# A change to a kernel

A Trainium2 kernel in raw Bass. Each change is traced through the code before it is run; then its result is given, and at the end why.

## The inputs

The reference program's inputs, by name, type and shape:

~~~text
x: float32 [50000, 128]
src: int32 [50000]
dst: int32 [50000]
edge_type_3: int32 [50000]
edge_type_8: int32 [50000]
L0_gnn_Wq: float32 [256, 128]
L0_gnn_bq: float32 [256]
L0_gnn_Wk: float32 [256, 128]
L0_gnn_bk: float32 [256]
L0_gnn_Wv: float32 [256, 128]
L0_gnn_bv: float32 [256]
L0_gnn_edge_emb: float32 [3, 256]
L0_gnn_Wo: float32 [128, 256]
L0_gnn_bo: float32 [128]
L1_gnn_weight: float32 [8, 128, 128]
L1_gnn_self_loop_weight: float32 [128, 128]
L1_gnn_bias: float32 [128]
~~~

## The kernel

This version passes the check below. Parts that the changes do not touch are left out, as marked.

~~~python
import concourse.bass as bass
from concourse import mybir
from contextlib import ExitStack
F32 = mybir.dt.float32
I32 = mybir.dt.int32
ALU = mybir.AluOpType
ACT = mybir.ActivationFunctionType
AX = mybir.AxisListType
P = 128
D = 128
H = 8
DH = 32
HID = H * DH
N = 50000
E = 50000
T3 = 3
R = 8
J = 4
BF16 = mybir.dt.bfloat16
NT = 7
NB = -(-E // (P * J))
COLS = NB * J
ROWS = NB * P * J
EG = 4
G = P // EG
TOK = EG * H
NN = ROWS // (P * NT)
SPLIT = 3
EPS = 1e-5
SCALE = float(DH) ** -0.5
def is_past(b, k):
    return not isinstance(b, int) or b >= k
def exists(b, n=NB):
    return not isinstance(b, int) or 0 <= b < n
def counts(eng, *values):
# ... lines 36 to 41 stand in the diff
    with ctx:
        def sb(name, shape, dt=F32):
            return ctx.enter_context(nc.sbuf_tensor(name, shape, dt))
        def sem(name):
            return ctx.enter_context(nc.semaphore(name))
# ... lines 47 to 52 stand in the diff
        rel_no = sb("rel_no", [P, R], I32)
        part_no = sb("part_no", [P, 1], I32)
        part_f = sb("part_f", [P, 1])
        minus_half = sb("minus_half", [P, 2 * NT])
# ... lines 57 to 67 left out
        TR = SPLIT * T3
# ... lines 69 to 77 left out
        b_self = sb("b_self", [P, D])
        raw = sb("raw", [P, 4, COLS], I32)
        gather_idx = sb("gather_idx", [P, NB, 2 * J], I32)
# ... lines 81 to 88 stand in the diff
        rstd = sb("rstd", [P, 2 * NT])
        nbias = sb("nbias", [P, 2 * NT])
        hg = sb("hg", [P, 2 * J, D])
# ... lines 92 to 106 left out
        vT = sb("vT", [P, G * TOK])
        m_strip = sb("m_strip", [P, H, P])
# ... lines 109 to 114 stand in the diff
        count = sb("count", [P, J])
        moved = sb("moved", [P, J])
        s_keys = sb("s_keys", [P, NB, J])
# ... lines 118 to 126 left out
        ps_a = psum[:, 0:1024]
        ps_b = psum[:, 1024:2048]
        ps_c = psum[:, 2048:3072]
        ps_d = psum[:, 3072:3584]
        ps_e = psum[:, 3584:4096]
# ... lines 132 to 135 left out
        loaded = sem("loaded")
        pads_ready = sem("pads_ready")
        const_pool = sem("const_pool")
# ... lines 139 to 141 left out
        x1_set = sem("x1_set")
        prep = sem("prep")
# ... lines 144 to 155 stand in the diff
        hTd_ready = sem("hTd_ready")
        q_psum = sem("q_psum")
# ... lines 158 to 167 left out
        aT_ready = sem("aT_ready")
        m_psum = sem("m_psum")
# ... lines 170 to 175 stand in the diff
        earlier_ready = sem("earlier_ready")
        count_ready = sem("count_ready")
# ... lines 178 to 180 left out
        o_psum = sem("o_psum")
        o_ready = sem("o_ready")
# ... lines 183 to 196 stand in the diff
        nself = sem("nself")
        nself_out = [sem(f"nself_out{u}") for u in range(2)]
# ... lines 199 to 204 stand in the diff
        rows2_psum = sem("rows2_psum")
        y_psum = sem("y_psum")
# ... lines 207 to 224 left out
        n_x = [piece(big[0], NT * u, NT) for u in range(4)]
        n_h = [piece(big[1], NT * u, NT) for u in range(2)]
        n_out = [piece(big[1], NT * (2 + u), NT) for u in range(2)]
# ... lines 228 to 233 stand in the diff
        r_key = [mx[:, 0:J], den[:, 0:J]]
        r_sum = [summed[:], m_dense[:, 0]]
        r_picked = [own_sc, a_tok, q_tok, v_tok]
# ... lines 237 to 259 stand in the diff
                    sp.wait_ge(o_psum, b)
                sp.wait_ge(m_ready, now)
                for j in range(J):
                    for q in range(4):
                        sp.dma_start(m_dense[DH * q:DH * (q + 1), :, j, :],
                                     m_strip[DH * j:DH * (j + 1), q::4, :]).then_inc(m_moved, 16)
# ... lines 266 to 282 stand in the diff
            sp.wait_ge(added, 16 * J * NB)
# ... lines 284 to 290 left out
            def fin_load(n, u, parts, first):
                if not first:
                    sp.wait_ge(fin_done, n - 1)
                sp.dma_start(f_x[u][0:parts], node_part(x1, n, parts)).then_inc(fin_in[u], 16)
                sp.dma_start(f_agg[u][0:parts], node_part(agg, n, parts)).then_inc(fin_in[u], 16)
            def node_part(t, n, parts):
                return t[bass.ds(n * (P * J), parts * J), :].rearrange("(p k) d -> p k d", k=J)
            def fin_store(n, u, parts):
                sp.wait_ge(fin_done, n + 1)
                sp.dma_start(node_part(out, n, parts), f_out[u][0:parts]).then_inc(fin_out[u], 16)
# ... lines 301 to 314 left out
            for u in range(2):
                sp.wait_ge(fin_out[u], 16 * (NB // 2))
        @block.gpsimd
        def _(pool):
            nc.gpsimd.iota(dump[:], [[0, COLS]], base=N, channel_multiplier=1).then_inc(const_pool, 1)
            nc.gpsimd.iota(col_less_row[:], [[1, P]], base=0, channel_multiplier=-1).then_inc(const_pool, 1)
            nc.gpsimd.iota(edge_of_row[:], [[0, EG]], base=0, channel_multiplier=1).then_inc(const_pool, 1)
            nc.gpsimd.iota(edge_no[:], [[1, EG]], base=0, channel_multiplier=0).then_inc(const_pool, 1)
            nc.gpsimd.iota(rel_no[:], [[1, R]], base=0, channel_multiplier=0).then_inc(const_pool, 1)
# ... lines 324 to 349 stand in the diff
                if is_past(b, 1) or j > 0:
                    pool.wait_ge(added, before)
                nc.gpsimd.indirect_dma_start(
# ... lines 353 to 366 stand in the diff
                    gather(i + 2, (0, 1))
                if add:
                    scatter(i - 3, 2)
                if fetch:
                    gather(i + 2, (2, 3))
                if add:
# ... lines 373 to 405 stand in the diff
                now, before = counts(pool, b + 1, b - 1)
                pool.wait_ge(const_pool, CONSTS)
                pool.wait_ge(g2idx, now)
                if is_past(b, 2):
                    pool.wait_ge(rT_psum, before)
            def scatter2(b, u, j):
                before, = counts(pool, 16 * (J * b + j))
                pool.wait_ge(const_pool, CONSTS)
                if is_past(b, 1) or j > 0:
                    pool.wait_ge(added2, before)
                nc.gpsimd.indirect_dma_start(
                    agg, bass.IndirectOffsetOnAxis(ap=r_idx[u][:, j:j + 1], axis=0),
                    r_sum[u][:, j, :], None, compute_op=ALU.add).then_inc(added2, 16)
            def body2(b, u):
# ... lines 420 to 430 left out
                if exists(b + 2):
# ... lines 432 to 438 stand in the diff
                for j in range(J):
                    gather2(u, u, j)
            with pool.Fori(0, NB - 3, 2) as b:
# ... lines 442 to 446 left out
        def _(dve):
            prep_n = [0]
            def then(ins):
                prep_n[0] += 1
                ins.then_inc(prep, 1)
                dve.wait_ge(prep, prep_n[0])
            nc.vector.memset(zeros[:], 0.0)
            dve.wait_ge(const_pool, CONSTS)
# ... lines 455 to 460 stand in the diff
            then(nc.vector.tensor_scalar(edge_of_row[:], edge_of_row[:], EG - 1, None, ALU.bitwise_and))
# ... lines 462 to 467 stand in the diff
            for s in range(2):
                key = by_batch(raw[:, s, :])
                tab = (src_tab, dst_tab)[s]
                nc.vector.scalar_tensor_tensor(gather_idx[:, :, J * s:J * (s + 1)], key, float(N), key,
                                               ALU.is_lt, ALU.mult)
# ... lines 473 to 478 stand in the diff
                then(nc.vector.tensor_scalar(split_mask[0:rows, 2:3], part_f[0:rows], float(2 * n), None, ALU.is_ge))
                then(nc.vector.tensor_tensor(split_mask[0:rows, 1:2], split_mask[0:rows, 3:4], split_mask[0:rows, 2:3],
                                             ALU.subtract))
                then(nc.vector.tensor_scalar(split_mask[0:rows, 0:1], part_f[0:rows], float(n), None, ALU.is_lt))
            def split(full, parts, rows, part, rest):
                then(nc.vector.tensor_copy(part, full))
                then(nc.vector.tensor_scalar(parts, part, split_mask[0:rows, 0:1], None, ALU.mult))
                last = full
                for n in (1, 2):
# ... lines 488 to 491 left out
                    last = rest
# ... lines 493 to 496 left out
            then(nc.vector.scalar_tensor_tensor(type_of_row[0:TR], type_of_row[0:TR], -float(T3), part_f[0:TR],
                                                ALU.mult, ALU.add))
            dve.wait_ge(type_psum, 1)
            then(nc.vector.tensor_tensor(type_f[:, 0, :], ps_d[0:TR, 0:D], bo3[:], ALU.add))
# ... lines 501 to 526 stand in the diff
                own = own_edge[:].unsqueeze(1).to_broadcast([P, G * H, EG])
                dve.wait_ge(s_psum, b + 1)
                nc.vector.tensor_tensor(ov, sv, own, ALU.mult).then_inc(soft, 1)
            def softmax(b):
# ... lines 531 to 534 left out
                nc.vector.tensor_reduce(sc[:].rearrange("p g h -> p (g h)"), ov, AX.X, ALU.add).then_inc(soft, 1)
# ... lines 536 to 542 left out
                nc.vector.tensor_reduce(den[:], ex[:], AX.X, ALU.add).then_inc(soft, 1)
# ... lines 544 to 549 left out
                nc.vector.tensor_tensor(av, pr[:].rearrange("p g h -> p (g h)").unsqueeze(2).to_broadcast([P, G * H, EG]),
                                        own, ALU.mult).then_inc(soft, 1)
# ... lines 552 to 562 left out
            def stage_edges(b):
# ... lines 564 to 569 stand in the diff
                dve.wait_ge(rows_psum, b + 1)
                if is_past(b, 1):
                    dve.wait_ge(sum_psum, b)
                nc.vector.tensor_tensor(same[:], ps_a[:, 0:512].rearrange("p (j e) -> p j e", j=J),
                                        edge_f[:, 0:J].unsqueeze(2).to_broadcast([P, J, P]), ALU.is_equal
# ... lines 575 to 583 left out
                nc.vector.tensor_reduce(count[:], earlier[:], AX.X, ALU.add).then_inc(count_ready, 1)
# ... lines 585 to 588 left out
                nc.vector.tensor_tensor(s_keys[:, bass.ds(b, 1), :].rearrange("p b j -> p (b j)"), moved[:],
                                        edge_f[:, 0:J], ALU.add).then_inc(key_kept, 1)
            def scatter_rows(b):
# ... lines 592 to 594 left out
                nc.vector.tensor_copy(s_idx[:], s_keys[:, bass.ds(b, 1), :].rearrange("p b j -> p (b j)")
                                      ).then_inc(sidx_ready, 1)
# ... lines 597 to 612 stand in the diff
                    repeats(i - 2)
# ... lines 614 to 650 stand in the diff
                    dve.wait_ge(nself_out[v], n * 8 - 8 * v)
                nc.vector.tensor_tensor(n_out[v], n_self_ps(v), b_self[:].unsqueeze(1).to_broadcast([P, NT, D]),
# ... lines 653 to 663 stand in the diff
                for u in range(4):
                    node_body(n + u, u)
            for n in range(NN, NN + 3):
                node_body(n, n % 4)
            def gather2_rows(b, u):
                if is_past(b, 2):
                    dve.wait_ge(gathered2[u], 16 * J * (b // 2) if isinstance(b, int) else b * 32 - 32 * u)
# ... lines 671 to 673 left out
            def rel_stage(b, u):
# ... lines 675 to 680 stand in the diff
                dve.wait_ge(edge2, b + 1)
                nc.vector.tensor_tensor(hot[u], r_edge[u][:, 2 * J:3 * J].unsqueeze(2).to_broadcast([P, J, R]),
# ... lines 683 to 691 left out
                nc.vector.tensor_tensor(earlier[:], r_same[u][:], lower[:].unsqueeze(1).to_broadcast([P, J, P]),
                                        ALU.mult).then_inc(earlier2, 1)
                dve.wait_ge(earlier2, b + 1)
                nc.vector.tensor_reduce(count[:], earlier[:], AX.X, ALU.add).then_inc(count2, 1)
# ... lines 696 to 749 left out
            def fin(n, u, parts):
# ... lines 751 to 753 left out
                nc.vector.scalar_tensor_tensor(f_out[u][0:parts], f_agg[u][0:parts], 0.0, f_x[u][0:parts],
                                               ALU.max, ALU.add).then_inc(fin_done, 1)
# ... lines 756 to 760 left out
            fin(NB - 2, 0, P)
# ... lines 762 to 767 stand in the diff
            act.dma_start(wo[:], woT.rearrange("(a p) o -> p a o", p=P)).then_inc(loaded, 16)
            act.dma_start(emb[:], embT.rearrange("(a p) t -> p a t", p=P)).then_inc(loaded, 16)
            act.dma_start(bo3[:], bo.rearrange("(a d) -> a d", a=1).to_broadcast([TR, D])).then_inc(loaded, 16)
            act.dma_start(w_rel[:], wrel.rearrange("r d o -> d r o")).then_inc(loaded, 16)
            act.dma_start(w_self[:], wself).then_inc(loaded, 16)
# ... lines 773 to 785 stand in the diff
                    act.wait_ge(added, 16 * J * b)
                nc.scalar.copy(summed[:].rearrange("p j d -> p (j d)"), ps_e[:]).then_inc(sum_ready, 1)
            def exponent(b):
                act.wait_ge(soft, 8 * b + 4)
                nc.scalar.activation(ex[:], cen[:], ACT.Exp, scale=SCALE).then_inc(ex_ready, 1)
# ... lines 791 to 796 left out
            def turned(b):
                act.wait_ge(hT_psum_s, b + 1)
                nc.scalar.copy(hTs[:], ps_d[:]).then_inc(hTs_ready, 1)
                act.wait_ge(hT_psum_d, b + 1)
                nc.scalar.copy(hTd[:], ps_e[:]).then_inc(hTd_ready, 1)
# ... lines 802 to 818 left out
            def edge_out(b):
                act.wait_ge(o_psum, b + 1)
                if is_past(b, 1):
                    act.wait_ge(sum_psum, b)
# ... lines 823 to 844 stand in the diff
            for i in range(3):
# ... lines 846 to 848 left out
            for i in range(NB - 1, NB + 2):
                body(i)
# ... lines 851 to 864 stand in the diff
                        act.wait_ge(nself_psum, n - 2)
                    nc.scalar.copy(n_T[1 - v][:, 0:NT * P], n_T_ps(1 - v)).then_inc(nT_ready, 1)
# ... lines 867 to 872 left out
            def rel_turned(b, u):
# ... lines 874 to 876 left out
                nc.scalar.copy(r_T[u][:], ps_d[:]).then_inc(rT_ready, 1)
# ... lines 878 to 896 left out
        def _(pe):
            pe.wait_ge(loaded, 16 * LOADS)
            pe.wait_ge(const_ready, 1)
            for a in range(2):
                last = nc.tensor.matmul(ps_d[0:TR, 0:D], emb[:, a, :], wo[:, a, :], start=(a == 0), stop=(a == 1))
# ... lines 902 to 908 stand in the diff
                    last = nc.tensor.transpose(ps_d[:, P * j:P * (j + 1)], hg[:, j, :], ident[:])
                last.then_inc(hT_psum_s, 1)
                if is_past(b, 4):
                    pe.wait_ge(sum_ready, b - 3)
                for j in range(J):
                    last = nc.tensor.transpose(ps_e[:, P * j:P * (j + 1)], hg[:, J + j, :], ident[:])
                last.then_inc(hT_psum_d, 1)
            def projection(dest, n, w, cols, done):
                for half in range(2):
# ... lines 918 to 920 left out
                    for h in range(4 * half, 4 * half + 4):
                        for s in range(4):
                            last = nc.tensor.matmul(dest[DH * s:DH * (s + 1), P * h:P * (h + 1)],
# ... lines 924 to 936 left out
            def values(b):
                turned = hTd[:].rearrange("d (j n c e) -> d c n j e", j=J, c=4, e=EG)
                pe.wait_ge(q_ready, b + 1)
                projection(ps_c, 2, wv, lambda c: turned[:, c], v_psum)
            def scores(b):
                now, before = counts(pe, b + 1, b - 2)
# ... lines 943 to 945 left out
                pe.wait_ge(q_ready, now)
                if is_past(b, 3):
                    pe.wait_ge(hot_ready, before)
                for g in range(G):
                    c = g % 4
                    last = nc.tensor.matmul(ps_a[TOK * c:TOK * (c + 1), P * (g // 4):P * (g // 4 + 1)],
                                            q_tok[:, TOK * g:TOK * (g + 1)],
                                            k_blk[:, g].rearrange("p j t -> p (j t)"), start=True, stop=True)
                last.then_inc(s_psum, 1)
            def messages(b):
                turned_all, now = counts(pe, 4 * (b + 1), b + 1)
                pe.wait_ge(const_ready, 1)
                pe.wait_ge(aT_ready, turned_all)
                pe.wait_ge(vT_ready, now)
                for n in range(G):
                    g8, j = n // J, n % J
                    last = nc.tensor.matmul(ps_b[DH * j:DH * (j + 1), P * g8:P * (g8 + 1)],
# ... lines 963 to 979 stand in the diff
                pe.wait_ge(hot_ready, b + 1)
                for j in range(J):
# ... lines 982 to 984 left out
                    last = nc.tensor.matmul(o, type_hot[:, P * j:P * (j + 1)], type_out[:], start=False, stop=True)
                last.then_inc(o_psum, 1)
            def tile_sums(b):
                pe.wait_ge(o_ready, b + 1)
                pe.wait_ge(same_ready, b + 1)
                for j in range(J):
                    last = nc.tensor.matmul(ps_e[:, P * j:P * (j + 1)], same[:, j, :], out_e[:, j, :],
                                            start=True, stop=True)
                last.then_inc(sum_psum, 1)
# ... lines 994 to 1003 stand in the diff
                    keys(i + 1)
# ... lines 1005 to 1013 stand in the diff
            values(0)
# ... lines 1015 to 1018 left out
            for i in range(NB - 1, NB + 2):
                body(i)
# ... lines 1021 to 1027 stand in the diff
                        last = nc.tensor.transpose(n_T_ps(v)[:, P * k:P * (k + 1)], n_h[v][:, k, :], ident[:])
                    last.then_inc(nT_psum, 1)
                if exists(n - 1, NN):
# ... lines 1031 to 1033 left out
                    for k in range(NT):
                        last = nc.tensor.matmul(n_self_ps(1 - v)[:, k, :], n_T[1 - v][:, P * k:P * (k + 1)], w_self[:],
                                                start=True, stop=True)
                    last.then_inc(nself_psum, 1)
# ... lines 1038 to 1043 left out
            def rel_turn(b, u):
                pe.wait_ge(gathered2[u], 16 * J * (b // 2 + 1) if isinstance(b, int) else b * 32 + 64 - 32 * u)
# ... lines 1046 to 1060 stand in the diff
                    pe.wait_ge(rT_ready, b + 1)
                for j in js:
# ... lines 1063 to 1065 left out
                    for a in range(2):
                        last = nc.tensor.matmul(y[:, 512 * a:512 * (a + 1)], r_T[u][:, P * j:P * (j + 1)],
                                                w_rel[:, 4 * a:4 * (a + 1), :].rearrange("p r o -> p (r o)"),
                                                start=True, stop=True)
                    last.then_inc(y_psum, 1)
            def rel_sums(b, u):
# ... lines 1072 to 1075 left out
                for j in range(J):
                    last = nc.tensor.matmul(ps_c[:, P * j:P * (j + 1)], r_same[u][:, j, :], r_sel[u][:, j, :],
# ... lines 1078 to 1098 left out
def kernel(**inputs):
# ... lines 1100 to 1103 left out
    def turned(name):
        return np.ascontiguousarray(np.asarray(inputs[name]).T)
# ... lines 1106 to 1126 left out
~~~

## The check

Each version is built for the chip and then run in the instruction-level simulator with its race detector on. The run must end, and the outputs must be finite and agree with the reference within bounds. A version can fail by a data race, a semaphore race, a deadlock, NaN or inf, wrong values, a read of memory that it has not written, or a refusal by the build. The simulator fills memory that was never written with NaN and refuses most reads of bytes that still belong to an earlier tile.

## Change 1, to the kernel above

~~~diff
--- before.py
+++ after.py
@@ -36,6 +36,7 @@
     return [v if isinstance(v, int) else eng.to_reg(v) for v in values]
 def build(nc, x, src, dst, et3, et8, wqT, bqR, wkT, bkR, wvT, bvR, embT, woT, bo, wrel, wself, bias1, out):
     x1 = nc.dram_tensor("x1", (ROWS, D), F32, kind="Internal").ap()
+    h1 = nc.dram_tensor("h1", (ROWS, D), F32, kind="Internal").ap()
     h2 = nc.dram_tensor("h2", (ROWS, D), F32, kind="Internal").ap()
     agg = nc.dram_tensor("agg", (ROWS, D), F32, kind="Internal").ap()
     ctx = ExitStack()
@@ -47,6 +48,7 @@
         ident = sb("ident", [P, P])
         lower = sb("lower", [P, P])
         col_less_row = sb("col_less_row", [P, P], I32)
+        ident_b = sb("ident_b", [P, P], BF16)
         own_edge = sb("own_edge", [P, EG])
         edge_of_row = sb("edge_of_row", [P, EG], I32)
         edge_no = sb("edge_no", [P, EG], I32)
@@ -81,8 +83,10 @@
         dump = sb("dump", [P, COLS], I32)
         src_tab = sb("src_tab", [P, NB, 3 * J])
         dst_tab = sb("dst_tab", [P, NB, 3 * J])
+        src_parts = sb("src_parts", [P, NB, 3 * J], BF16)
+        dst_parts = sb("dst_parts", [P, NB, 3 * J], BF16)
+        key_bits = sb("key_bits", [P, COLS], I32)
         g_idx = sb("g_idx", [P, 2 * J], I32)
-        xg = sb("xg", [P, 2 * J, D])
         stats = sb("stats", [P, 2 * NT, 6])
         mv = sb("mv", [P, 2 * NT, 2])
         var_e = sb("var_e", [P, 2 * NT])
@@ -109,6 +113,8 @@
         m_dense = sb("m_dense", [P, 2, J, P])
         edge_f = sb("edge_f", [P, 3 * J])
         edge_f2 = sb("edge_f2", [P, 3 * J])
+        edge_p = sb("edge_p", [P, 3 * J], BF16)
+        edge_p2 = sb("edge_p2", [P, 3 * J], BF16)
         same = sb("same", [P, J, P])
         same_b = sb("same_b", [P, J, P])
         earlier = sb("earlier", [P, J, P])
@@ -144,12 +150,6 @@
         block = ctx.enter_context(nc.Block())
         gidx_ready = sem("gidx_ready")
         gathered = sem("gathered")
-        stats_done = sem("stats_done")
-        mv_done = sem("mv_done")
-        var_ready = sem("var_ready")
-        rstd_ready = sem("rstd_ready")
-        nbias_ready = sem("nbias_ready")
-        h_ready = sem("h_ready")
         hT_psum_s = sem("hT_psum_s")
         hT_psum_d = sem("hT_psum_d")
         hTs_ready = sem("hTs_ready")
@@ -170,6 +170,7 @@
         m_ready = sem("m_ready")
         m_moved = sem("m_moved")
         edge_ready = sem("edge_ready")
+        parts_ready = sem("parts_ready")
         rows_psum = sem("rows_psum")
         same_ready = sem("same_ready")
         hot_ready = sem("hot_ready")
@@ -183,14 +184,20 @@
         sum_psum = sem("sum_psum")
         sum_ready = sem("sum_ready")
         added = sem("added")
-        node_in = [sem(f"node_in{u}") for u in range(4)]
-        nstats = sem("nstats")
-        nmv = sem("nmv")
-        nvar = sem("nvar")
-        nrstd = sem("nrstd")
-        nbias_n = sem("nbias_n")
-        nh = sem("nh")
-        nh_out = [sem(f"nh_out{u}") for u in range(2)]
+        class NodeSems:
+            def __init__(self, name):
+                self.loaded = [sem(f"{name}_loaded{u}") for u in range(4)]
+                self.stats = sem(f"{name}_stats")
+                self.mv = sem(f"{name}_mv")
+                self.var = sem(f"{name}_var")
+                self.rstd = sem(f"{name}_rstd")
+                self.bias = sem(f"{name}_bias")
+                self.h = sem(f"{name}_h")
+                self.h_out = [sem(f"{name}_h_out{u}") for u in range(2)]
+        first = NodeSems("first")
+        tail_loaded = sem("tail_loaded")
+        x1_out = [sem(f"x1_out{u}") for u in range(4)]
+        second = NodeSems("second")
         nT_psum = sem("nT_psum")
         nT_ready = sem("nT_ready")
         nself_psum = sem("nself_psum")
@@ -199,6 +206,7 @@
         g2idx = sem("g2idx")
         gathered2 = [sem(f"gathered2_{u}") for u in range(2)]
         edge2 = sem("edge2")
+        parts2 = sem("parts2")
         hot2 = sem("hot2")
         rT_psum = sem("rT_psum")
         rT_ready = sem("rT_ready")
@@ -228,6 +236,7 @@
         n_T = [q_tok, v_tok]
         r_T = [hTs, hTd]
         r_edge = [edge_f, edge_f2]
+        r_parts = [edge_p, edge_p2]
         r_same = [same, same_b]
         r_sel = [out_e, out_b]
         r_idx = [s_idx, s_idx_b]
@@ -237,23 +246,55 @@
         f_x = [piece(big[0], J * u, J) for u in range(2)]
         f_agg = [piece(big[0], J * (2 + u), J) for u in range(2)]
         f_out = [piece(big[1], J * u, J) for u in range(2)]
+        TAIL = (N - (NN - 1) * P * NT) // NT
+        TAIL_ROWS = N - (NN - 1) * P * NT - TAIL * NT
         LOADS = 24
-        PREP_STEPS = 31
+        PREP_STEPS = 35
         CONSTS = 8
         @block.sync
         def _(sp):
-            sp.dma_start(x1[0:N, :].rearrange("(a b) d -> a (b d)", a=80),
-                         x.rearrange("(a b) d -> a (b d)", a=80)).then_inc(x1_set, 16)
+            def node_rows(t, n):
+                return t[bass.ds(n * (P * NT), P * NT), :].rearrange("(p k) d -> p k d", k=NT)
             sp.wait_ge(pads_ready, 1)
-            whole = E // COLS
-            for i, t in enumerate((src, dst, et3, et8)):
-                full = t[0:whole * COLS].rearrange("(p c) -> p c", c=COLS)
-                sp.dma_start(raw[0:112, i, :], full[0:112, :]).then_inc(loaded, 16)
-                sp.dma_start(raw[112:whole, i, :], full[112:whole, :]).then_inc(loaded, 16)
-                sp.dma_start(raw[whole:whole + 1, i, 0:E - whole * COLS],
-                             t[whole * COLS:E].rearrange("(a c) -> a c", a=1)).then_inc(loaded, 16)
             sp.dma_start(x1[N:N + P, :], zeros[:]).then_inc(x1_set, 16)
             sp.dma_start(x1[N + P:ROWS, :], zeros[0:ROWS - N - P, :]).then_inc(x1_set, 16)
+            def load_x(n, u):
+                free, copied = counts(sp, NT * (n - 3), n * 4 - 4 * u)
+                if is_past(n, 4):
+                    sp.wait_ge(first.h, free)
+                    sp.wait_ge(x1_out[u], copied)
+                if isinstance(n, int) and n == NN - 1:
+                    sp.dma_start(n_x[u][TAIL:TAIL + 1, 0:TAIL_ROWS], x[N - TAIL_ROWS:N, :].rearrange(
+                        "(p k) d -> p k d", p=1)).then_inc(tail_loaded, 16)
+                    sp.wait_ge(tail_loaded, 16)
+                    sp.dma_start(n_x[u][0:TAIL], x[n * P * NT:n * P * NT + TAIL * NT, :].rearrange(
+                        "(p k) d -> p k d", k=NT)).then_inc(first.loaded[u], 16)
+                else:
+                    sp.dma_start(n_x[u], node_rows(x, n)).then_inc(first.loaded[u], 16)
+            def store_x(n, u):
+                if isinstance(n, int) and n == NN - 1:
+                    sp.dma_start(x1[n * P * NT:n * P * NT + TAIL * NT, :].rearrange(
+                        "(p k) d -> p k d", k=NT), n_x[u][0:TAIL]).then_inc(x1_out[u], 16)
+                    sp.dma_start(x1[N - TAIL_ROWS:N, :].rearrange(
+                        "(p k) d -> p k d", p=1), n_x[u][TAIL:TAIL + 1, 0:TAIL_ROWS]).then_inc(x1_out[u], 16)
+                else:
+                    sp.dma_start(node_rows(x1, n), n_x[u]).then_inc(x1_out[u], 16)
+            def first_body(n, u):
+                arrived, normal = counts(sp, (n - 2) * 4 + 16 - 4 * ((u + 2) % 4), NT * (n - 1))
+                if exists(n, NN):
+                    load_x(n, u)
+                if exists(n - 2, NN):
+                    sp.wait_ge(first.loaded[(u + 2) % 4], arrived)
+                    store_x(n - 2, (u + 2) % 4)
+                    sp.wait_ge(first.h, normal)
+                    sp.dma_start(node_rows(h1, n - 2), n_h[u % 2]).then_inc(first.h_out[u % 2], 16)
+            for n in range(4):
+                first_body(n, n)
+            with sp.Fori(4, NN - 7, 4) as n:
+                for u in range(4):
+                    first_body(n + u, u)
+            for n in range(NN - 4, NN + 2):
+                first_body(n, n % 4)
             def move_messages(b):
                 now, = counts(sp, b + 1)
                 if is_past(b, 1):
@@ -266,17 +307,15 @@
             move_messages(0)
             with sp.Fori(1, NB) as b:
                 move_messages(b)
-            def node_rows(t, n):
-                return t[bass.ds(n * (P * NT), P * NT), :].rearrange("(p k) d -> p k d", k=NT)
             def node_body(n, u):
                 free, normal, summed_up = counts(sp, NT * (n - 3), NT * (n - 1), n - 3)
                 if exists(n, NN):
                     if is_past(n, 4):
-                        sp.wait_ge(nh, free)
-                    sp.dma_start(n_x[u], node_rows(x1, n)).then_inc(node_in[u], 16)
+                        sp.wait_ge(second.h, free)
+                    sp.dma_start(n_x[u], node_rows(x1, n)).then_inc(second.loaded[u], 16)
                 if exists(n - 2, NN):
-                    sp.wait_ge(nh, normal)
-                    sp.dma_start(node_rows(h2, n - 2), n_h[u % 2]).then_inc(nh_out[u % 2], 16)
+                    sp.wait_ge(second.h, normal)
+                    sp.dma_start(node_rows(h2, n - 2), n_h[u % 2]).then_inc(second.h_out[u % 2], 16)
                 if exists(n - 4, NN):
                     sp.wait_ge(nself, summed_up)
                     sp.dma_start(node_rows(agg, n - 4), n_out[u % 2]).then_inc(nself_out[u % 2], 16)
@@ -324,26 +363,39 @@
             nc.gpsimd.iota(part_no[:], [[0, 1]], base=0, channel_multiplier=1).then_inc(const_pool, 1)
             nc.gpsimd.memset(minus_half[:], -0.5).then_inc(const_pool, 1)
             nc.gpsimd.iota(head_no[:], [[1, 4], [0, P]], base=0, channel_multiplier=0).then_inc(const_pool, 1)
+            pool.wait_ge(const_pool, CONSTS)
+            def node_scale(s, n, u):
+                pool.wait_ge(s.var, n + 1)
+                if is_past(n, 2):
+                    pool.wait_ge(s.h, NT * (n - 1))
+                part = slice(NT * u, NT * (u + 1))
+                nc.gpsimd.tensor_tensor(rstd[:, part], var_e[:, part], minus_half[:, part], ALU.pow
+                                        ).then_inc(s.rstd, 1)
+            def node_scales(s):
+                node_scale(s, 0, 0)
+                node_scale(s, 1, 1)
+                with pool.Fori(2, NN - 1, 2) as n:
+                    for u in range(2):
+                        node_scale(s, n + u, u)
+            node_scales(first)
+            pool.wait_ge(first.h, NT * NN)
+            for u in range(4):
+                pool.wait_ge(x1_out[u], 16 * (NN // 4) + (16 if u == 3 else 0))
             nc.gpsimd.memset(flat(k_blk), 0.0).then_inc(blocks_zero, 1)
+            for u in range(2):
+                pool.wait_ge(first.h_out[u], 16 * (NN // 2))
             nc.gpsimd.memset(flat(a_blk), 0.0).then_inc(blocks_zero, 1)
-            pool.wait_ge(const_pool, CONSTS)
-            def norm_scale(b):
-                pool.wait_ge(var_ready, b + 1)
-                if is_past(b, 1):
-                    pool.wait_ge(h_ready, 2 * J * b)
-                nc.gpsimd.tensor_tensor(rstd[:, 0:2 * J], var_e[:, 0:2 * J], minus_half[:, 0:2 * J], ALU.pow
-                                        ).then_inc(rstd_ready, 1)
             def gather(b, slots):
                 for s in slots:
                     nc.gpsimd.indirect_dma_start(
-                        xg[:, s, :], None, x,
+                        hg[:, s, :], None, h1,
                         bass.IndirectOffsetOnAxis(ap=g_idx[:, s:s + 1], axis=0)).then_inc(gathered, 16)
             def gather_may_start(b):
-                now, before = counts(pool, b + 1, 2 * J * b)
+                now, before = counts(pool, b + 1, b)
                 pool.wait_ge(const_pool, CONSTS)
                 pool.wait_ge(gidx_ready, now)
                 if is_past(b, 1):
-                    pool.wait_ge(h_ready, before)
+                    pool.wait_ge(hT_psum_d, before)
             def scatter(b, j):
                 before, = counts(pool, 16 * (J * b + j))
                 pool.wait_ge(const_pool, CONSTS)
@@ -353,14 +405,11 @@
                     x1, bass.IndirectOffsetOnAxis(ap=s_idx[:, j:j + 1], axis=0),
                     summed[:, j, :], None, compute_op=ALU.add).then_inc(added, 16)
             def body(i):
-                add, fetch, norm = exists(i - 3), exists(i + 2), exists(i + 1)
+                add, fetch = exists(i - 3), exists(i + 2)
                 if add:
                     pool.wait_ge(sum_ready, i - 2)
                     pool.wait_ge(sidx_ready, i - 2)
                     scatter(i - 3, 0)
-                if norm:
-                    norm_scale(i + 1)
-                if add:
                     scatter(i - 3, 1)
                 if fetch:
                     gather_may_start(i + 2)
@@ -373,33 +422,20 @@
                     scatter(i - 3, 3)
                 if fetch:
                     gather(i + 2, (4, 5, 6, 7))
-            gather_may_start(0)
-            gather(0, range(2 * J))
-            norm_scale(0)
-            gather_may_start(1)
-            gather(1, range(2 * J))
+            for b in range(2):
+                gather_may_start(b)
+                gather(b, range(2 * J))
             for i in range(3):
                 body(i)
-            pool.wait_ge(x1_set, 48)
+            pool.wait_ge(x1_set, 32)
             with pool.Fori(3, NB - 2) as i:
                 body(i)
             for i in range(NB - 2, NB + 3):
                 body(i)
-            def node_scale(n, u):
-                pool.wait_ge(nvar, n + 1)
-                if is_past(n, 2):
-                    pool.wait_ge(nh, NT * (n - 1))
-                part = slice(NT * u, NT * (u + 1))
-                nc.gpsimd.tensor_tensor(rstd[:, part], var_e[:, part], minus_half[:, part], ALU.pow
-                                        ).then_inc(nrstd, 1)
-            node_scale(0, 0)
-            node_scale(1, 1)
-            with pool.Fori(2, NN - 1, 2) as n:
-                for u in range(2):
-                    node_scale(n + u, u)
+            node_scales(second)
             def gather2(b, u, j):
                 nc.gpsimd.indirect_dma_start(
-                    xg[:, J * u + j, :], None, h2,
+                    hg[:, J * u + j, :], None, h2,
                     bass.IndirectOffsetOnAxis(ap=g_idx[:, J * u + j:J * u + j + 1], axis=0)
                 ).then_inc(gathered2[u], 16)
             def gather2_may_start(b, u):
@@ -432,7 +468,7 @@
                     gather2(b + 2, u, 3)
                 scatter2(b, u, 3)
             for u in range(2):
-                pool.wait_ge(nh_out[u], 16 * (NN // 2))
+                pool.wait_ge(second.h_out[u], 16 * (NN // 2))
                 pool.wait_ge(nself_out[u], 16 * (NN // 2))
             for u in range(2):
                 gather2_may_start(u, u)
@@ -455,6 +491,7 @@
             for i in range(2):
                 nc.vector.tensor_copy(raw[:, i, :], dump[:])
             then(nc.vector.memset(raw[:, 2:4, :], 0))
+            nc.vector.tensor_scalar(ident_b[:], col_less_row[:], 0.0, None, ALU.is_equal)
             nc.vector.tensor_scalar(ident[:], col_less_row[:], 0.0, None, ALU.is_equal).then_inc(pads_ready, 1)
             nc.vector.tensor_scalar(lower[:], col_less_row[:], 0.0, None, ALU.is_lt)
             nc.vector.tensor_copy(part_f[:], part_no[:])
@@ -462,6 +499,36 @@
             nc.vector.tensor_tensor(own_edge[:], edge_of_row[:], edge_no[:], ALU.is_equal)
             nc.vector.tensor_tensor(head_cols[:], edge_of_row[0:BR, 0:1].unsqueeze(2).to_broadcast([BR, 4, P]),
                                     head_no[0:BR], ALU.is_equal).then_inc(const_ready, 1)
+            def node_moments(s, n, u):
+                v = u % 2
+                dve.wait_ge(s.loaded[u], 16 * (n // 4 + 1) if isinstance(n, int) else n * 4 + 16 - 4 * u)
+                if is_past(n, 2):
+                    dve.wait_ge(s.bias, n - 1)
+                for k in range(NT):
+                    nc.vector.bn_stats(stats[:, NT * v + k, :], n_x[u][:, k, :]).then_inc(s.stats, 1)
+                here, = counts(dve, NT * (n + 1))
+                dve.wait_ge(const_pool, CONSTS)
+                dve.wait_ge(s.stats, here)
+                for k in range(NT):
+                    nc.vector.bn_aggr(mv[:, NT * v + k, :], stats[:, NT * v + k, :]).then_inc(s.mv, 1)
+                dve.wait_ge(s.mv, NT * (n + 1))
+                nc.vector.tensor_scalar(var_e[:, NT * v:NT * (v + 1)], mv[:, NT * v:NT * (v + 1), 1], EPS, None,
+                                        ALU.add).then_inc(s.var, 1)
+            def node_bias(s, n, v):
+                dve.wait_ge(s.rstd, n + 1)
+                if is_past(n, 2):
+                    dve.wait_ge(s.h, NT * (n - 1))
+                part = slice(NT * v, NT * (v + 1))
+                nc.vector.scalar_tensor_tensor(nbias[:, part], mv[:, part, 0], -1.0, rstd[:, part],
+                                               ALU.mult, ALU.mult).then_inc(s.bias, 1)
+            def first_body(n, u):
+                node_moments(first, n, u)
+                node_bias(first, n, u % 2)
+            for n in range(4):
+                first_body(n, n)
+            with dve.Fori(4, NN - 3, 4) as n:
+                for u in range(4):
+                    first_body(n + u, u)
             dve.wait_ge(loaded, 16 * LOADS)
             def by_batch(t):
                 return t.rearrange("p (b j) -> p b j", j=J)
@@ -473,6 +540,11 @@
                 nc.vector.tensor_copy(tab[:, :, 0:J], key)
                 nc.vector.tensor_tensor(tab[:, :, J:2 * J], by_batch(dump[:]), key, ALU.subtract)
                 then(nc.vector.tensor_copy(tab[:, :, 2 * J:3 * J], by_batch(raw[:, 2 + s, :])))
+                parts = (src_parts, dst_parts)[s]
+                nc.vector.tensor_copy(parts[:, :, 2 * J:3 * J], by_batch(raw[:, 2 + s, :]))
+                then(nc.vector.tensor_scalar(key_bits[:], raw[:, s, :], 255, None, ALU.bitwise_and))
+                nc.vector.tensor_tensor(parts[:, :, 0:J], key, by_batch(key_bits[:]), ALU.subtract)
+                then(nc.vector.tensor_copy(parts[:, :, J:2 * J], by_batch(key_bits[:])))
             def masks(rows):
                 n = rows // SPLIT
                 then(nc.vector.tensor_scalar(split_mask[0:rows, 3:4], part_f[0:rows], float(n), None, ALU.is_ge))
@@ -501,26 +573,10 @@
             split(type_f[:], type_out[:], TR, split_part[0:TR, 0:1, 0:D], split_rest[0:TR, 0:1, 0:D])
             assert prep_n[0] == PREP_STEPS
             def gather_rows(b):
+                if is_past(b, 1):
+                    dve.wait_ge(gathered, 16 * 2 * J * b)
                 nc.vector.tensor_copy(g_idx[:], gather_idx[:, bass.ds(b, 1), :].rearrange("p b j -> p (b j)")
                                       ).then_inc(gidx_ready, 1)
-            def moments(b):
-                dve.wait_ge(gathered, 16 * 2 * J * (b + 1))
-                for s in range(2 * J):
-                    nc.vector.bn_stats(stats[:, s, :], xg[:, s, :]).then_inc(stats_done, 1)
-                here, before = counts(dve, 2 * J * (b + 1), b)
-                dve.wait_ge(const_pool, CONSTS)
-                dve.wait_ge(stats_done, here)
-                if is_past(b, 1):
-                    dve.wait_ge(nbias_ready, before)
-                for s in range(2 * J):
-                    nc.vector.bn_aggr(mv[:, s, :], stats[:, s, :]).then_inc(mv_done, 1)
-                dve.wait_ge(mv_done, 2 * J * (b + 1))
-                nc.vector.tensor_scalar(var_e[:, 0:2 * J], mv[:, 0:2 * J, 1], EPS, None, ALU.add
-                                        ).then_inc(var_ready, 1)
-            def norm_bias(b):
-                dve.wait_ge(rstd_ready, b + 1)
-                nc.vector.scalar_tensor_tensor(nbias[:, 0:2 * J], mv[:, 0:2 * J, 0], -1.0, rstd[:, 0:2 * J],
-                                               ALU.mult, ALU.mult).then_inc(nbias_ready, 1)
             def scores_first(b):
                 sv = ps_a[:].rearrange("p (n e) -> p n e", e=EG)
                 ov = own_sc[:].rearrange("p (n e) -> p n e", e=EG)
@@ -564,6 +620,8 @@
                 if is_past(b, 1):
                     dve.wait_ge(rows_psum, b)
                     dve.wait_ge(key_kept, b)
+                nc.vector.tensor_copy(edge_p[:], src_parts[:, bass.ds(b, 1), :].rearrange("p b j -> p (b j)")
+                                      ).then_inc(parts_ready, 1)
                 nc.vector.tensor_copy(edge_f[:], src_tab[:, bass.ds(b, 1), :].rearrange("p b j -> p (b j)")
                                       ).then_inc(edge_ready, 1)
             def repeats(b):
@@ -597,16 +655,12 @@
             def body(i):
                 if exists(i - 3):
                     scatter_rows(i - 3)
-                if exists(i + 1):
-                    moments(i + 1)
-                if exists(i + 2):
-                    gather_rows(i + 2)
                 if exists(i - 2):
                     stage_edges(i - 2)
                 if exists(i):
                     scores_first(i)
-                if exists(i + 1):
-                    norm_bias(i + 1)
+                if exists(i + 2):
+                    gather_rows(i + 2)
                 if exists(i):
                     softmax(i)
                 if exists(i - 2):
@@ -614,37 +668,13 @@
                 if exists(i):
                     turn_attention(i)
             gather_rows(0)
-            moments(0)
             gather_rows(1)
-            norm_bias(0)
             for i in range(3):
                 body(i)
             with dve.Fori(3, NB - 2) as i:
                 body(i)
             for i in range(NB - 2, NB + 3):
                 body(i)
-            def node_moments(n, u):
-                v = u % 2
-                dve.wait_ge(node_in[u], 16 * (n // 4 + 1) if isinstance(n, int) else n * 4 + 16 - 4 * u)
-                if is_past(n, 2):
-                    dve.wait_ge(nbias_n, n - 1)
-                for k in range(NT):
-                    nc.vector.bn_stats(stats[:, NT * v + k, :], n_x[u][:, k, :]).then_inc(nstats, 1)
-                here, = counts(dve, NT * (n + 1))
-                dve.wait_ge(const_pool, CONSTS)
-                dve.wait_ge(nstats, here)
-                for k in range(NT):
-                    nc.vector.bn_aggr(mv[:, NT * v + k, :], stats[:, NT * v + k, :]).then_inc(nmv, 1)
-                dve.wait_ge(nmv, NT * (n + 1))
-                nc.vector.tensor_scalar(var_e[:, NT * v:NT * (v + 1)], mv[:, NT * v:NT * (v + 1), 1], EPS, None,
-                                        ALU.add).then_inc(nvar, 1)
-            def node_bias(n, v):
-                dve.wait_ge(nrstd, n + 1)
-                if is_past(n, 2):
-                    dve.wait_ge(nh, NT * (n - 1))
-                part = slice(NT * v, NT * (v + 1))
-                nc.vector.scalar_tensor_tensor(nbias[:, part], mv[:, part, 0], -1.0, rstd[:, part],
-                                               ALU.mult, ALU.mult).then_inc(nbias_n, 1)
             def node_self(n, v):
                 dve.wait_ge(nself_psum, n + 1)
                 if is_past(n, 2):
@@ -653,11 +683,11 @@
                                         ALU.add).then_inc(nself, 1)
             def node_body(n, u):
                 if exists(n, NN):
-                    node_moments(n, u)
+                    node_moments(second, n, u)
                 if exists(n - 3, NN):
                     node_self(n - 3, (u + 1) % 2)
                 if exists(n, NN):
-                    node_bias(n, u % 2)
+                    node_bias(second, n, u % 2)
             for n in range(4):
                 node_body(n, n)
             with dve.Fori(4, NN - 3, 4) as n:
@@ -675,6 +705,8 @@
                 if is_past(b, 2):
                     dve.wait_ge(key2, b - 1)
                     dve.wait_ge(rows2_psum, b - 1)
+                nc.vector.tensor_copy(r_parts[u][:], dst_parts[:, bass.ds(b, 1), :].rearrange("p b j -> p (b j)")
+                                      ).then_inc(parts2, 1)
                 nc.vector.tensor_copy(r_edge[u][:], dst_tab[:, bass.ds(b, 1), :].rearrange("p b j -> p (b j)")
                                       ).then_inc(edge2, 1)
             def rel_repeats(b, u):
@@ -762,6 +794,14 @@
             fin(NB - 1, 1, (N - (NB - 1) * P * J) // J)
         @block.scalar
         def _(act):
+            act.wait_ge(pads_ready, 1)
+            whole = E // COLS
+            for i, t in enumerate((src, dst, et3, et8)):
+                full = t[0:whole * COLS].rearrange("(p c) -> p c", c=COLS)
+                act.dma_start(raw[0:112, i, :], full[0:112, :]).then_inc(loaded, 16)
+                act.dma_start(raw[112:whole, i, :], full[112:whole, :]).then_inc(loaded, 16)
+                act.dma_start(raw[whole:whole + 1, i, 0:E - whole * COLS],
+                              t[whole * COLS:E].rearrange("(a c) -> a c", a=1)).then_inc(loaded, 16)
             act.dma_start(wq[:], wqT).then_inc(loaded, 16)
             act.dma_start(wk[:], wkT).then_inc(loaded, 16)
             act.dma_start(wv[:], wvT).then_inc(loaded, 16)
@@ -773,13 +813,20 @@
             act.dma_start(b_self[:], bias1.rearrange("(a d) -> a d", a=1).to_broadcast([P, D])).then_inc(loaded, 16)
             for n, b in enumerate((bqR, bkR, bvR)):
                 act.dma_start(b_in[:, n, :], b).then_inc(loaded, 16)
-            def normalise(b):
-                act.wait_ge(nbias_ready, b + 1)
-                if is_past(b, 1):
-                    act.wait_ge(hT_psum_d, b)
-                for s in range(2 * J):
-                    nc.scalar.activation(hg[:, s, :], xg[:, s, :], ACT.Relu, scale=rstd[:, s:s + 1],
-                                         bias=nbias[:, s:s + 1]).then_inc(h_ready, 1)
+            def normalise(s, n, u):
+                v = u % 2
+                act.wait_ge(s.bias, n + 1)
+                if is_past(n, 2):
+                    act.wait_ge(s.h_out[v], n * 8 - 8 * v)
+                for k in range(NT):
+                    nc.scalar.activation(n_h[v][:, k, :], n_x[u][:, k, :], ACT.Relu,
+                                         scale=rstd[:, NT * v + k:NT * v + k + 1],
+                                         bias=nbias[:, NT * v + k:NT * v + k + 1]).then_inc(s.h, 1)
+            for n in range(4):
+                normalise(first, n, n)
+            with act.Fori(4, NN - 3, 4) as n:
+                for u in range(4):
+                    normalise(first, n + u, u)
             def tile_sums(b):
                 act.wait_ge(sum_psum, b + 1)
                 if is_past(b, 1):
@@ -823,22 +870,21 @@
                 nc.scalar.copy(out_e[:].rearrange("p j d -> p (j d)"), ps_d[:]).then_inc(o_ready, 1)
             def body(i):
                 if exists(i + 1):
-                    normalise(i + 1)
+                    turned(i + 1)
                 if exists(i):
                     exponent(i)
                 if exists(i - 1):
                     messages(i - 1)
                 if exists(i + 1):
-                    turned(i + 1)
                     keys_and_queries(i + 1)
                 if exists(i - 2):
                     edge_out(i - 2)
-                    tile_sums(i - 2)
                 if exists(i + 1):
                     values(i + 1)
+                if exists(i - 2):
+                    tile_sums(i - 2)
             act.wait_ge(blocks_zero, 2)
             act.wait_ge(loaded, 16 * LOADS)
-            normalise(0)
             turned(0)
             keys_and_queries(0)
             values(0)
@@ -851,14 +897,9 @@
             def node_body(n, u):
                 v = u % 2
                 if exists(n, NN):
-                    act.wait_ge(nbias_n, n + 1)
                     if is_past(n, 2):
-                        act.wait_ge(nh_out[v], n * 8 - 8 * v)
                         act.wait_ge(nT_psum, n - 1)
-                    for k in range(NT):
-                        nc.scalar.activation(n_h[v][:, k, :], n_x[u][:, k, :], ACT.Relu,
-                                             scale=rstd[:, NT * v + k:NT * v + k + 1],
-                                             bias=nbias[:, NT * v + k:NT * v + k + 1]).then_inc(nh, 1)
+                    normalise(second, n, u)
                 if exists(n - 1, NN):
                     act.wait_ge(nT_psum, n)
                     if is_past(n, 3):
@@ -902,7 +943,7 @@
             last.then_inc(type_psum, 1)
             pe.wait_ge(prep, PREP_STEPS)
             def turn(b):
-                pe.wait_ge(h_ready, 2 * J * (b + 1))
+                pe.wait_ge(gathered, 16 * 2 * J * (b + 1))
                 if is_past(b, 4):
                     pe.wait_ge(o_ready, b - 3)
                 for j in range(J):
@@ -963,17 +1004,22 @@
                                             vT[:, TOK * n:TOK * (n + 1)],
                                             a_blk[:, n].rearrange("p c t -> p (c t)"), start=True, stop=True)
                 last.then_inc(m_psum, 1)
+            def key_rows(dest, parts, j):
+                for k in range(2):
+                    last = nc.tensor.matmul(dest, parts[:, J * k + j:J * k + j + 1].to_broadcast([P, P]), ident_b[:],
+                                            start=(k == 0), stop=(k == 1))
+                return last
             def rows(b):
-                pe.wait_ge(edge_ready, b + 1)
+                pe.wait_ge(parts_ready, b + 1)
                 if exists(b + 2):
                     pe.wait_ge(soft, 8 * (b + 2) + 1)
                 elif is_past(b, 1):
                     pe.wait_ge(hot_ready, b)
-                for f in (0, 1):
-                    for j in range(J):
-                        c = 2 * J * f + j
-                        last = nc.tensor.transpose(ps_a[:, 512 * f + P * j:512 * f + P * (j + 1)],
-                                                   edge_f[:, c:c + 1].to_broadcast([P, P]), ident[:])
+                for j in range(J):
+                    key_rows(ps_a[:, P * j:P * (j + 1)], edge_p, j)
+                    last = nc.tensor.matmul(ps_a[:, 512 + P * j:512 + P * (j + 1)],
+                                            edge_p[:, 2 * J + j:2 * J + j + 1].to_broadcast([P, P]), ident_b[:],
+                                            start=True, stop=True)
                 last.then_inc(rows_psum, 1)
             def edge_out(b):
                 pe.wait_ge(m_moved, 256 * (b + 1))
@@ -994,10 +1040,10 @@
             def body(i):
                 if exists(i):
                     scores(i)
+                if exists(i + 1):
+                    turn(i + 1)
                 if exists(i - 1):
                     messages(i - 1)
-                if exists(i + 1):
-                    turn(i + 1)
                 if exists(i - 2):
                     rows(i - 2)
                 if exists(i + 1):
@@ -1005,9 +1051,10 @@
                     queries(i + 1)
                 if exists(i - 2):
                     edge_out(i - 2)
-                    tile_sums(i - 2)
                 if exists(i + 1):
                     values(i + 1)
+                if exists(i - 2):
+                    tile_sums(i - 2)
             turn(0)
             keys(0)
             queries(0)
@@ -1021,7 +1068,7 @@
             def node_body(n, u):
                 v = u % 2
                 if exists(n, NN):
-                    pe.wait_ge(nh, NT * (n + 1))
+                    pe.wait_ge(second.h, NT * (n + 1))
                     if is_past(n, 2):
                         pe.wait_ge(nT_ready, n - 1)
                     for k in range(NT):
@@ -1046,15 +1093,14 @@
                 if is_past(b, 1):
                     pe.wait_ge(rT_ready, b)
                 for j in range(J):
-                    last = nc.tensor.transpose(ps_d[:, P * j:P * (j + 1)], xg[:, J * u + j, :], ident[:])
+                    last = nc.tensor.transpose(ps_d[:, P * j:P * (j + 1)], hg[:, J * u + j, :], ident[:])
                 last.then_inc(rT_psum, 1)
             def rel_rows(b, u):
-                pe.wait_ge(edge2, b + 1)
+                pe.wait_ge(parts2, b + 1)
                 if is_past(b, 1):
                     pe.wait_ge(same2, b)
                 for j in range(J):
-                    last = nc.tensor.transpose(ps_e[:, P * j:P * (j + 1)],
-                                               r_edge[u][:, j:j + 1].to_broadcast([P, P]), ident[:])
+                    last = key_rows(ps_e[:, P * j:P * (j + 1)], r_parts[u], j)
                 last.then_inc(rows2_psum, 1)
             def rel_products(b, u, js):
                 if 0 in js:
~~~

### Trace

1. Hunks in order.
- New DRAM tensor `h1`; new SBUF `ident_b`, `src_parts`, `dst_parts`, `key_bits`, `edge_p`, `edge_p2`; `xg` is removed.
- Batch norm semaphores go. `parts_ready`, `parts2`, `tail_loaded`, `x1_out` and two `NodeSems` sets arrive.
- `TAIL`, `TAIL_ROWS`; `PREP_STEPS` goes 31 to 35.
- sync: x is loaded tile by tile, then stored to `x1` and, normalised, to `h1`.
- gpsimd: `node_scales(first)`, later memsets of `k_blk` and `a_blk`; gathers read `h1` into `hg`.
- vector: `ident_b`, a first norm pass, key parts, `gather_rows` with a wait, `edge_p` copied before `edge_f`, body reordered, `r_parts`.
- scalar: raw loads, shared `normalise`, body reordered.
- tensor: `turn` waits on `gathered`, `key_rows` in bf16, `turn` and `tile_sums` moved.

2. Sizes: NB = 98, COLS = 392, ROWS = 50176, NN = 56. The last tile starts at 55*896 = 49280, leaving 720 rows: TAIL = 102, TAIL_ROWS = 6. `n_x[3][0:102]` takes 714 rows and partition 102 takes 6. Are the other bytes of that tile unwritten? Slot 3 held tile 51 in full, so they are old finite values. They reach only `h1` rows from 50000 on, and `gather_idx` is key times (key < N), so a padded key gathers row 0.

3. Slot reuse in `load_x`: n = 4, u = 0 waits `x1_out[0]` at 16, one store. n = 55, u = 3 waits 220 - 12 = 208, 13 stores (tiles 3 to 51), and `first.h` at 364, tiles 0 to 51. The loop covers bases 4 to 48, so tiles 4 to 51; the tail runs 52 to 57. At n = 57 `arrived` is 220 + 16 - 12 = 224, 14 loads of slot 3. `tail_loaded` is waited before the DMA that raises `first.loaded[3]`, so the six rows have landed as well.

4. `pool` waits `x1_out[u]` at 224, and 240 for u = 3, whose last tile stores twice. `first.h_out[u]` is awaited at 448 = 28 tiles. `normalise` waits 8n - 8v: 16 at n = 2, 48 at n = 6. All totals agree. The definition of `big` is left out; the memsets of `k_blk` and `a_blk` wait for every reader and store of the first pass, and scalar work on batches waits `blocks_zero` 2.

5. Zero rows: two DMAs give `x1_set` 32, awaited before the first scatter at i = 3. `loaded` still has 12 raw DMAs plus 12 others = 24. Prep steps: two more `then` per s give 4, so 35.

6. Norm buffers: tile n rewrites `stats` and `mv` after `s.bias` n - 1, `rstd` and `nbias` after `s.h` 7(n - 1). In the second pass `rstd` is written by the engine that waited for all 392 of `first.h`. This is ordered.

7. bf16 parts: the low part is at most 255, and the high part is a multiple of 256 up to 195*256, also for dump keys to 50127. Both have 8 significant bits, so are exact. `key_rows` gives out[m, n] = part[n]. The four groups share one bank, but each closes before the next `start`; clearing bits leaves finished data alone, as the Trainium skill's PSUM page states.

8. Gathers: `gather_rows(b)` waits 128b on `gathered`, so batch b - 1 has read `g_idx`. `hg` is refilled after `hT_psum_d` reaches b. At body i, the gather for i + 2 needs `turn(i + 1)`, which needs gathers issued in body i - 1. There is no cycle. The earlier `turned(i + 1)` overwrites `hTs` and `hTd` after transposes that follow `values(i)` on the tensor queue, and matmuls complete in order.

9. `ps_e` after moving `tile_sums`: `turn(b)` waits `sum_ready` b - 3, given in body b - 2. The sum then comes after `values`, whose `q_ready` follows the scalar engine's read of `ps_e`. Nothing is left open.

10. Now `stage_edges`. It issues the copy to `edge_p` with `parts_ready`, then the copy to `edge_f` with `edge_ready`. Formerly `rows` waited `edge_ready` b + 1, so `rows_psum` b + 1 implied that `edge_f` was complete. Now `rows` waits `parts_ready` b + 1, raised by the copy before. What orders `edge_f` for `repeats`? Its opening lines are printed without a gap: `dve.wait_ge(rows_psum, b + 1)`, `dve.wait_ge(sum_psum, b)`, then the `tensor_tensor` that reads `edge_f[:, 0:J]`. Neither wait covers the second copy; `sum_psum` b belongs to the batch before.

11. Does other vector work cover it? For i up to 97, `scores_first(i)` and `softmax(i)` stand between, and the waits on `soft` are for vector instructions later than the copy, which can close the gap. At i = 98, `exists(98)` and `exists(100)` are false: `scores_first`, `gather_rows` and `softmax` all vanish. `stage_edges(96)` is then followed at once by `repeats(96)`. The same holds at i = 99 for batch 97. There the `edge_f` write and its read are adjacent on one engine, and no wait covers the write. The Trainium skill's Vector engine page says that the drain between operations does not make a same-engine read-after-write safe and a semaphore is needed. The kernel itself waits on its own increments elsewhere, such as `earlier2`.

12. The second phase has the same split: `r_parts` then `r_edge`. There `dve.wait_ge(edge2, b + 1)` stands directly at the head of `rel_repeats`, which closes it. The first phase has no counterpart on `edge_ready`.

13. `gather2` now fills `hg`; its last readers are the transposes, long finished before `second.h_out`. `gather2_may_start` stands in print, with its `rT_psum` wait kept.

14. Weighing: tile counts, tail rows, exactness and slot reuse all close. The one fault is the lost ordering of `edge_f` in batches 96 and 97, present on every schedule since no chain of waits joins write and read. The expected result is a reported data race on `edge_f` in SBUF, late in the first phase; the values would probably even be right.

Verdict before the run: it fails with a data race (chance of passing: 10 in 100).

### Result

The version failed with a data race.

~~~text
RaceCondition: Single-core race (core 0)
READ(edge_f) without proper synchronization with prior op WRITE(edge_f) which is DVE instruction #3188, but this READ is only synchronized with DVE instructions through #3187.
Prior Instruction I-1678 : DVE TensorCopy out=[dt.float32@edge_f_set:[[12, 128], [1, 12]]] in=[dt.float32@src_tab_set+1152:[[1176, 128], [1, 12]]]  update:S[edge_ready]++1
Current Instruction I-1681 : DVE TensorTensor wait:S[sum_psum]>=96 out=[dt.float32@same_set:[[512, 128], [1, 512]]] in=[dt.float32@psum_set:[[4096, 128], [1, 512]], dt.float32@edge_f_set:[[12, 128], [1, 4], [0, 128]]] op=AluOpType.is_equal  update:S[same_ready]++1
~~~

## Trying a fix

Steps 10 and 11 found this: DVE instruction #3188 is the `edge_f` copy, left unordered once `rows` waits on `parts_ready`. `sum_psum` at 96 belongs to batch 96's read. The repair needs `edge_ready` at b + 1 in `repeats`, where it covers every batch.

~~~diff
--- before.py
+++ after.py
@@ -626,4 +626,5 @@
                                       ).then_inc(edge_ready, 1)
             def repeats(b):
+                dve.wait_ge(edge_ready, b + 1)
                 dve.wait_ge(rows_psum, b + 1)
                 if is_past(b, 1):
~~~

The copy to `edge_f` raises `edge_ready` once a batch, so b + 1 covers it exactly, and the copy for the next batch comes after this wait. The copy stands earlier on the same queue, so no cycle arises. `rel_repeats` already waits `edge2`. No buffer grows. What remains is that the report at batch 96 may have hidden a fault in the second phase, such as the reuse of `hg` or `edge_p`; their printed waits look sufficient. Chance of passing: 83 in 100.

The patched version passed the check.

The patched version passed, which confirms that the report at batch 96 hid no second fault that the check can see; it was not run on a chip. The patch cures the fault: it waits for the increment of the very write that `repeats` reads. It gives up nothing of the change, since `rows` still waits on `parts_ready` and not on `edge_ready`. No other printed place needs mending, as `rel_repeats` already waits on `edge2`.

## Why change 1 failed

The deciding rule is that program order on the vector engine does not order a read after a write. The Trainium skill's Vector engine page says so and asks for a semaphore. Before the change `rows` waited `edge_ready` b + 1, so its reply through `rows_psum` carried the order to `repeats`.

On a chip the order is likewise not guaranteed. The small copy likely ends well before the matmuls that raise `rows_psum`, so actual harm is unclear; not run.

The trace in hindsight. The verdict before the run was right, for the right cause. Steps 10 and 11 decided it, and both hold for batches 96 and 97. Step 10's "Neither wait covers the second copy" is false for batches up to 95: there `rows` also waits for `soft` at `8 * (b + 2) + 1`, which `scores_first(b + 2)` raises later on the vector queue than the `edge_f` copy, so `rows_psum` at b + 1 covers that copy. For batches 96 and 97 `exists(b + 2)` is false, and `rows` waits only for `hot_ready` at b, which belongs to the batch before, besides `parts_ready`. Step 11's cover by `softmax` for earlier batches and step 9's account of `q_ready` rest partly on left-out lines. The message fits step 11, since batch 96 is the first one named. The pass of the patched version settles, for the simulator, the doubts over slot reuse, the tail tile, the bf16 parts and the moved `tile_sums`. Batch 97 racing in the same way is shown by no run.

To carry over. When a consumer on another engine is switched to a new buffer and semaphore, look for reads of the old buffer that relied on its reply, and check the last loop trips, where the instructions and waits in between drop out.
